# A change to a kernel

A Trainium2 kernel in raw Bass. Each change is traced through the code before it is run; then its result is given, and at the end why.

## The inputs

From the reference program:

~~~python
kernel_name = 'mk_flamingo_gated_d1_seqx_r4_55e778'
~~~

The reference program's inputs, by name, type and shape:

~~~text
x: float32 [4, 512, 512]
itok_BxS_13_99985: int32 [4, 512]
ctx_2048: float32 [4, 512, 512]
g_xattn: float32 [1]
g_ffn: float32 [1]
L0_ffn_gate_w: float32 [1408, 512]
L0_ffn_up_w: float32 [1408, 512]
L0_ffn_down_w: float32 [512, 1408]
L0_ffn_gate_s: float32 [1408]
L0_ffn_up_s: float32 [1408]
L0_ffn_down_s: float32 [512]
~~~

## The kernel

This version passes the check below. Parts that the changes do not touch are left out, as marked.

~~~python
from contextlib import ExitStack
import concourse.bass as bass
from concourse import mybir
from concourse.bass import ds
F32 = mybir.dt.float32
F32R = mybir.dt.float32r
FP16 = mybir.dt.float16
I32 = mybir.dt.int32
U32 = mybir.dt.uint32
ALU = mybir.AluOpType
ACT = mybir.ActivationFunctionType
AX = mybir.AxisListType.X
P = 128
TOKENS = 2048
D = 512
KC = D // P
EXPERTS = 4
VOCAB = 25000
PER_EXPERT = VOCAB // EXPERTS
TILES = TOKENS // P
STEPS = TILES + EXPERTS - 1
CT = TOKENS // P
INTER = 1408
IC = INTER // P
BLOCK = 4
BLOCKS = TILES // BLOCK
PIECE = INTER // 2
# ... lines 28 to 36 stand in the diff
LO_BITS = (1 << 12) - 1
PASSES = [(0, 0), (1, 0), (0, 1)]
CTX_WORDS = EXPERTS * KC * 2 * D
XBUF_WORDS = BLOCK * 2 * D
PREP_AT = {5: 0, 6: 1, 7: 2, 8: 3}
def ring_slot(k):
    return (k + 4) % RING
def row_slot(b, t):
    return (RING + BLOCK * b + t) % ROWS
def down_slot(c):
# ... lines 47 to 52 stand in the diff
    x1_v = scratch[0:TOKENS, :].rearrange("(t p) h -> p t h", p=P)
    with ExitStack() as ctx:
        def sb(name, shape, dt):
            return ctx.enter_context(nc.sbuf_tensor(name, shape, dt))
        def psum(name):
            return ctx.enter_context(nc.psum_tensor(name, [P, D], F32))
        def sem(name):
            return ctx.enter_context(nc.semaphore(name))
# ... lines 61 to 71 left out
        ident = sb("ident", [P, P], F32)
# ... lines 73 to 81 left out
        gg = sb("gg", [P, 2], F32)
        tg = sb("tg", [P, 2], F32)
        gidx = sb("gidx", [P, STEPS], U32)
        sidx = sb("sidx", [P, STEPS], U32)
# ... lines 86 to 91 stand in the diff
        checked = nc.alloc_sbuf_tensor_at("checked", [P, 2, D], I32, offset=spare)
        junk = nc.alloc_sbuf_tensor_at("junk", [P, PIECE], F32, offset=spare + 2 * D * 4)
        low_bits = tmp[:, :].bitcast(I32)
        wgu_bytes = 2 * KC * 2 * INTER * 4
        ctx_in_bytes = EXPERTS * KC * D * 4
        ctx_in = nc.alloc_sbuf_tensor_at("ctx_in", [P, EXPERTS, KC, D], F32,
                                         offset=wgu_base + wgu_bytes - ctx_in_bytes)
        route_at = [wgu_base + 3 * 2 * INTER * 4]
        def rt(name, shape, dt):
            count = 1
            for n in shape[1:]:
                count *= n
            at = route_at[0]
            route_at[0] = (at + count * (2 if dt == FP16 else 4) + 31) // 32 * 32
# ... lines 106 to 144 stand in the diff
        packed = rt("packed", [1, 2], I32)
        bank = [psum(f"bank{n}") for n in range(8)]
        z_ps, y_ps, g_ps, u_ps = bank[0], bank[1], bank[0], bank[1]
# ... lines 148 to 155 left out
        def xbuf(b):
            base = CTX_WORDS - XBUF_WORDS * (b % 2)
            return work[:, ds(base, XBUF_WORDS)]
        def xpart(b, u, s):
            base = CTX_WORDS - XBUF_WORDS * (b % 2)
            return work[:, ds(base + (2 * u + s) * D, D)]
        def hpart(s, last=False):
            if last:
                return hp[0][:, s, :]
            return work[:, CTX_WORDS + (2 + s) * D:CTX_WORDS + (3 + s) * D]
        def ctx_w(e, c, s):
            return work[:, ds(e * (KC * 2 * D) + (c * 2 + s) * D, D)]
        def down_w(c, s):
            return work[:, (c * 2 + s) * D:(c * 2 + s + 1) * D]
        names = """ids_in small_in consts route_pe route_sb route_step tables_ready
            piece_landed piece_hi piece_lo down_hi down_lo x_landed stored rows_a rows_b
            bn_parts bn_mv var_ready rstd_ready xn_ready xt_done xhi_ready xlo_ready
# ... lines 173 to 203 stand in the diff
                sp.dma_start(raw[:, ds(at, 1), :], gu_v[:, ds(row, 1), ds(half_, 1), :])\
                  .then_inc(S["piece_landed"], 16)
            for q in range(RAWS):
                if q:
                    sp.wait_ge(S["piece_landed"], 16 * q)
                piece(q % RAWS, q // 2, q % 2)
            def check_row(c):
                sp.dma_start(checked[:, ds(c % 2, 1), :], dw_v[ds(c, 1)].bitcast(I32)
                             .rearrange("c p h -> p c h")).then_inc(S["check_landed"], 16)
            check_row(0)
            sp.wait_ge(S["check_landed"], 16)
            check_row(1)
            def next_piece(q):
                *at, split, all_before = piece_at(q)
                sp.wait_ge(S["piece_landed"], all_before)
                hold(sp)
# ... lines 220 to 235 stand in the diff
                    at = row_slot(b, 2 * half_)
                    sp.dma_start(rows[:, at:at + 2, :], x1_v[:, t:t + 2, :]).then_inc(landed, 16)
                    if b == 0 and half_ == 0:
                        sp.wait_ge(S["stored"], 16 * 16)
            sp.wait_ge(S["stored"], 16 * (BLOCK + EXPERTS - 1))
# ... lines 241 to 247 left out
            sp.wait_ge(S["down_lo"], IC)
            load_rows(1)
            for b in range(2, BLOCKS):
                sp.wait_ge(S["out_stored"], 16 * BLOCK * (b - 1))
                load_rows(b)
            sp.wait_ge(S["out_stored"], 16 * BLOCK * (BLOCKS - 1))
            for t in range(BLOCK):
# ... lines 255 to 284 stand in the diff
                    .then_inc(S["stored"], 16)
            def inverse_std(m):
                pool.wait_ge(S["var_ready"], m + 1)
                pool.tensor_tensor(rstd[:, 0:1], ve[:, 0:1], half[:, :], ALU.pow)\
                    .then_inc(S["rstd_ready"], 1)
            def first_inverse_std(t):
# ... lines 291 to 325 stand in the diff
                    pool.wait_ge(S["index_now"], 2 * (k - 1))
                    hold(pool)
# ... lines 328 to 331 left out
            for k in range(14, STEPS + 1):
                if k + 2 < STEPS:
                    inverse_std(k + 2)
                elif k < STEPS:
# ... lines 336 to 347 stand in the diff
                        inverse_std(STEPS + BLOCK * (b + 1) + t)
                for u in range(BLOCK):
# ... lines 350 to 359 left out
                        rows[:, row_slot(b, t), :], None).then_inc(done, 16)
        @block.scalar
# ... lines 362 to 373 stand in the diff
            def h_hi(k, last=False):
                act.wait_ge(S["ht_done"], k + 1)
                act.activation(hpart(0, last), ht_ps[:, :], ACT.Copy).then_inc(S["hhi_ready"], 1)
            def silu(k):
                act.wait_ge(S["z_done"], k + 1)
                act.activation(sh[:, :], z_ps[:, :], ACT.Silu).then_inc(S["silu_ready"], 1)
            def piece_hi(q):
                act.wait_ge(S["piece_landed"], 16 * (q + 1))
                act.activation(wgu[:, ds(q // 2, 1), 0, ds(q % 2 * PIECE, PIECE)],
                               raw[:, ds(q % RAWS, 1), :], ACT.Copy).then_inc(S["piece_hi"], 1)
            def piece_sum(q):
# ... lines 385 to 393 stand in the diff
                silu(k)
                x_hi(k + 1, 0, 0)
# ... lines 396 to 434 left out
        def _(dve):
            steps = [0]
            def then(ins):
# ... lines 438 to 523 stand in the diff
                hold(dve)
                dve.bn_aggr(mv[:, 0, :], bn[:, 0, :]).then_inc(S["bn_mv"], 1)
# ... lines 526 to 543 left out
            def first_norm(t):
# ... lines 545 to 548 left out
                dve.tensor_scalar((tmp, xn)[t % 2][:, :], rows[:, row_slot(0, t), :],
                                  mv[:, 1 + t, 0:1], rstd[:, 1 + t:2 + t],
                                  ALU.subtract, ALU.mult).then_inc(S["xn_ready"], 1)
            def x_lo(m, b, u, turned=xt_ps):
                dve.wait_ge(S["xhi_ready"], m + 1)
# ... lines 554 to 560 stand in the diff
            def h_lo(k, last=False):
                dve.wait_ge(S["hhi_ready"], k + 1)
                dve.tensor_tensor(hpart(1, last), ht_ps[:, :], hpart(0, last).bitcast(F32), ALU.subtract)\
                   .then_inc(S["hlo_ready"], 1)
            def update(k):
                at = ring_slot(k)
                dve.wait_ge(S["y_done"], k + 1)
                dve.scalar_tensor_tensor(out=rows[:, ds(at, 1), :], in0=y_ps[:, :].unsqueeze(1),
                                         scalar=tg[:, 0:1], in1=rows[:, ds(at, 1), :],
                                         op0=ALU.mult, op1=ALU.add).then_inc(S["rows_ready"], 1)
            def piece_lo(q):
                dve.wait_ge(S["piece_hi"], q + 1)
                at = ds(q % 2 * PIECE, PIECE)
                dve.tensor_tensor(wgu[:, ds(q // 2, 1), 1, at], raw[:, ds(q % RAWS, 1), :],
                                  wgu[:, ds(q // 2, 1), 0, at].bitcast(F32), ALU.subtract)\
# ... lines 576 to 582 stand in the diff
                   .then_inc(S["bits_done"], 1)
            def step(k):
                h_lo(k - 1)
                norm(k + 1, ring_slot(k + 1))
                landed(k + 2)
                stats(k + 2, ring_slot(k + 2))
                piece_lo(k - 1)
# ... lines 590 to 627 stand in the diff
            first_stats(0)
            hidden(17)
# ... lines 630 to 633 left out
            dve.wait_ge(S["sums_done"], PIECES)
# ... lines 635 to 692 left out
            def add(b, u):
                at = row_slot(b, (u + 2) % BLOCK)
# ... lines 695 to 728 left out
                mlp_block(b)
            mlp_block(BLOCKS - 1, last=True)
# ... lines 731 to 746 stand in the diff
                pe.wait_ge(S["xn_ready"], STEPS + t + 1)
                for c in range(KC):
                    mm = pe.transpose(bank[2 + t][:, c * P:(c + 1) * P],
                                      (tmp, xn)[t % 2][:, c * P:(c + 1) * P], ident[:, :])
                mm.then_inc(S["xt_done"], 1)
            def turn_x(m):
                pe.wait_ge(S["xn_ready"], m + 1)
                if not isinstance(m, int) or m:
                    pe.wait_ge(S["xlo_ready"], m)
# ... lines 756 to 832 stand in the diff
                second_product(17, 2 if empty else 1, e=e_17)
                first_turn_x(2)
                first_turn_x(3)
# ... lines 836 to 842 stand in the diff
            with pe.If(no_18 > 0):
                last_tiles(empty=True)
            with pe.Else():
                last_tiles(empty=False)
            def inner_product(out_ps, b, row, c, passes):
                last = len(passes) * KC - 1
                for n in range(last + 1):
                    (w, s), h = passes[n // KC], n % KC
                    moving = xbuf(b).rearrange("p (u s h j) -> p s h u j", u=BLOCK, s=2, h=KC)[:, s, h]
                    mm = pe.matmul(out_ps[:, :], wgu[:, row + h, w, c * P:(c + 1) * P], moving,
                                   start=n == 0, stop=n == last)
                return mm
            def down_product(b, c, passes):
                pe.wait_ge(S["hlo_ready"], STEPS + IC * b + c + 1)
                pe.wait_ge(S["down_lo"], c + 1)
                for u in range(BLOCK):
# ... lines 859 to 862 left out
                    for n, (w, s) in enumerate(passes):
                        mm = pe.matmul(acc_ps[u][:, :], hslot(c)[:, s, u * P:(u + 1) * P],
# ... lines 865 to 920 left out
~~~

## The check

Each version is built for the chip and then run in the instruction-level simulator with its race detector on. The run must end, and the outputs must be finite and agree with the reference within bounds. A version can fail by a data race, a semaphore race, a deadlock, NaN or inf, wrong values, a read of memory that it has not written, or a refusal by the build. The simulator fills memory that was never written with NaN and refuses most reads of bytes that still belong to an earlier tile.

## Change 1, to the kernel above

~~~diff
--- before.py
+++ after.py
@@ -28,9 +28,9 @@
 PIECES = 2 * KC * 2
 RING = 6
 ROWS = 8
-POOL_LO = 5
-POOL_LO_NEXT = 7
-POOL_LO_LATE = 14
+ROUND = 1.5 * 2 ** 30
+CHECK_AT = 6
+FIRST = 2
 PACKED = 15
 RAWS = 4
 EPS = 1e-5
@@ -47,6 +47,7 @@
     return 2 + (c + 3) % 4
 def build(nc, x, ids, ctxT, g_x, g_f, guT, dwT, gate_s, up_s, down_s, out):
     scratch = nc.dram_tensor("x1_rows", [2 * TOKENS + STEPS * P, D], F32).ap()
+    by_rank = nc.dram_tensor("token_by_rank", [TOKENS, 1], U32).ap()
     ctx_v = ctxT.rearrange("e (c p) f -> e p c f", p=P)
     gu_v = guT.rearrange("(r p) (v n) -> p r v n", p=P, v=2)
     dw_v = dwT.rearrange("(c p) h -> c p h", p=P)
@@ -86,6 +87,8 @@
         oidx = sb("oidx", [P, TILES], U32)
         tiles = sb("tiles", [1, 2, STEPS], I32)
         inow = sb("inow", [P, 2], U32)
+        rank_i = sb("rank_i", [P, CT], U32)
+        token_i = sb("token_i", [P, CT], U32)
         hp = [nc.alloc_sbuf_tensor_at(f"hp{n}", [P, 2, D], F32R, offset=at) for n, at in enumerate(
             (raw_base, raw_base + 2 * D * 4, work_base + IC * 2 * D * 4))]
         spare = work_base + (CTX_WORDS + XBUF_WORDS // 2) * 4
@@ -106,39 +109,36 @@
             assert route_at[0] <= wgu_base + wgu_bytes - ctx_in_bytes
             return nc.alloc_sbuf_tensor_at(name, shape, dt, offset=at)
         ids_i = rt("ids_i", [P, CT], I32)
-        ids_f = rt("ids_f", [P, CT], F32)
-        at_least = rt("at_least", [P, EXPERTS + 1, CT], F32)
-        of = rt("of", [P, EXPERTS, CT], F32)
-        ones_f = rt("ones_f", [P, EXPERTS * CT], F32)
-        seen = rt("seen", [P, EXPERTS, CT], F32)
-        here = rt("here", [P, EXPERTS], F32)
-        here16 = rt("here16", [P, EXPERTS], FP16)
-        tri = rt("tri", [P, P], FP16)
+        bound = rt("bound", [P, EXPERTS - 1, CT], I32)
+        at_least = rt("at_least", [P, EXPERTS + 1, CT], FP16)
+        of = rt("of", [P, EXPERTS, CT], FP16)
+        ones_f = rt("ones_f", [P, EXPERTS * CT], FP16)
+        seen = rt("seen", [P, 1 + EXPERTS * CT], FP16)
+        not_before = rt("not_before", [P, P], FP16)
         ones16 = rt("ones16", [P, P], FP16)
-        before = rt("before", [P, 2, EXPERTS], F32)
-        pad_i = rt("pad_i", [P, EXPERTS], I32)
-        pad = rt("pad", [P, EXPERTS], F32)
-        pad_end = rt("pad_end", [P, EXPERTS], F32)
-        end = rt("end", [P, EXPERTS], F32)
-        small = [rt(f"small{n}", [P, EXPERTS], F32) for n in range(6)]
-        pos = [rt(f"pos{n}", [P, EXPERTS, CT], F32) for n in range(3)]
-        slot = rt("slot", [P, CT], F32)
-        shift = rt("shift", [P, CT], F32)
+        minus16 = rt("minus16", [P, P], FP16)
+        half_tile = rt("half_tile", [P, 2, EXPERTS], FP16)
+        rounded = rt("rounded", [P, EXPERTS], F32)
+        gap = rt("gap", [P, EXPERTS], F32)
+        pad = rt("pad", [1, EXPERTS], F32)
+        pad_end = rt("pad_end", [1, EXPERTS], F32)
+        own_rank = rt("own_rank", [P, EXPERTS, CT], F32)
         rank = rt("rank", [P, CT], F32)
-        place_i = rt("place_i", [P, 2, CT], I32)
-        low_i = rt("low_i", [P, 2, CT], I32)
-        high_i = rt("high_i", [P, 2, CT], I32)
-        low = rt("low", [P, 2, CT], F32)
-        high = rt("high", [P, 2, CT], F32)
-        iota_p = rt("iota_p", [P, P], F32)
-        token = rt("token", [P, CT], F32)
+        slots = [rt(f"slots{n}", [P, CT], F32) for n in range(EXPERTS - 1)]
+        tile_up = rt("tile_up", [P, CT], F32)
+        minus_low = rt("minus_low", [P, CT], FP16)
+        high = rt("high", [P, CT], FP16)
+        rank_up = rt("rank_up", [P, CT], FP16)
+        token = rt("token", [P, CT], FP16)
+        token_0 = rt("token_0", [P, CT], FP16)
+        minus_j = rt("minus_j", [P, P, CT], FP16)
+        is_low = rt("is_low", [P, P, CT], FP16)
+        tile_of = rt("tile_of", [P, STEPS, CT], FP16)
+        is_high = rt("is_high", [P, STEPS, CT], FP16)
+        in_tile = rt("in_tile", [P, 2, STEPS, CT], FP16)
         dump = rt("dump", [P, STEPS], F32)
+        empty = rt("empty", [P, STEPS], F32)
         tile_at = rt("tile_at", [1, STEPS], F32)
-        is_low = [rt(f"is_low{n}", [P, CT, P], FP16) for n in range(2)]
-        is_high = rt("is_high", [P, CT, 3, STEPS], FP16)
-        is_high2 = rt("is_high2", [P, CT, TILES], FP16)
-        table = rt("table", [P, 3, STEPS], F32)
-        empty = rt("empty", [P, 2, STEPS], F32)
         owner = rt("owner", [1, 4, STEPS], F32)
         shifts = rt("shifts", [1, PACKED], I32)
         shifted = rt("shifted", [1, 2, PACKED], I32)
@@ -173,31 +173,28 @@
             z_done y_done silu_ready h_ready ht_done hhi_ready hlo_ready u_done rows_ready
             scaled gates_ready dsb_ready ctx_hi ctx_lo out_stored index_now held
             check_landed bits_done sums_done loose_step loose_ready loose_counted flag_ready
-            acc_done oidx_ready table_loaded""".split()
+            acc_done oidx_ready table_loaded low_ready first_ready rank_ready ranked bits_clear""".split()
         S = {n: sem(n) for n in names}
+        first_landed = [sem(f"first_landed{k}") for k in range(FIRST)]
         ctx_landed = [sem(f"ctx_landed{e}") for e in range(EXPERTS)]
         down_landed = [sem(f"down_landed{n}") for n in range(4)]
         last_stored = [sem(f"last_stored{t}") for t in range(BLOCK)]
         def hold(eng):
             eng.sem_inc(S["held"])
-        def ctx_lo(eng, n):
-            eng.wait_ge(S["ctx_hi"], n + 1)
-            eng.tensor_tensor(ctx_w(n // KC, n % KC, 1), ctx_in[:, n // KC, n % KC, :],
-                              ctx_w(n // KC, n % KC, 0).bitcast(F32), ALU.subtract)\
-               .then_inc(S["ctx_lo"], 1)
         block = ctx.enter_context(nc.Block())
         @block.sync
         def _(sp):
             sp.dma_start(ids_i[:, :], ids).then_inc(S["ids_in"], 16)
             for e in range(EXPERTS):
                 sp.dma_start(ctx_in[:, e], ctx_v[e]).then_inc(ctx_landed[e], 16)
-            sp.wait_ge(S["x_landed"], 16)
             for s, src in enumerate((gate_s, up_s)):
                 sp.dma_start(gs[:, s, :], src).then_inc(S["small_in"], 16)
             sp.wait_ge(S["table_loaded"], 1)
             for s, src in enumerate((g_x, g_f)):
                 sp.dma_start(gg[:, s:s + 1], src.partition_broadcast(P)).then_inc(S["small_in"], 16)
+            sp.wait_ge(first_landed[FIRST - 1], 16)
             sp.dma_start(dsb[:, :], down_s.partition_broadcast(P)).then_inc(S["small_in"], 16)
+            sp.wait_ge(S["x_landed"], 16)
             def piece_at(q):
                 return sp.snap(q % RAWS), sp.snap(q // 2), sp.snap(q % 2), sp.snap(q - RAWS + 1), sp.snap(16 * q)
             def piece(at, row, half_):
@@ -220,16 +217,27 @@
                 sp.wait_ge(S["piece_lo"], split)
                 hold(sp)
                 piece(*at)
-            with sp.Fori(RAWS, RAWS + IC - 2) as q:
+            checks_from = CHECK_AT + RAWS
+            with sp.Fori(RAWS, checks_from) as q:
                 next_piece(q)
-                c, c_before, c_checked = sp.snap(q - 2), sp.snap(16 * (q - 2)), sp.snap(q - 2)
+            with sp.Fori(checks_from, PIECES) as q:
+                next_piece(q)
+                before_q = CHECK_AT + RAWS - 2
+                c, c_before, c_checked = (sp.snap(q - before_q), sp.snap(16 * (q - before_q)),
+                                          sp.snap(q - before_q))
                 sp.wait_ge(S["check_landed"], c_before)
                 hold(sp)
                 sp.wait_ge(S["bits_done"], c_checked)
                 hold(sp)
                 check_row(c)
-            with sp.Fori(RAWS + IC - 2, PIECES) as q:
-                next_piece(q)
+            for c in range(2 + PIECES - checks_from, IC):
+                sp.wait_ge(S["check_landed"], 16 * c)
+                sp.wait_ge(S["bits_done"], c)
+                check_row(c)
+            sp.wait_ge(S["ranked"], 16 * CT)
+            sp.dma_start(oidx[:, :], by_rank.rearrange("(t p) o -> p (t o)", p=P),
+                         allow_slow_non_contiguous=True)\
+              .then_inc(S["oidx_ready"], 16)
             def load_rows(b):
                 for half_, landed in enumerate((S["rows_a"], S["rows_b"])):
                     t = BLOCK * b + 2 * half_
@@ -255,30 +263,47 @@
                 sp.wait_ge(last_stored[t], 16)
         @block.gpsimd
         def _(pool):
+            exact = dict(allow_small_or_imprecise_dtypes=True)
             pool.memset(half[:, :], -0.5).then_inc(S["consts"], 1)
-            pool.memset(ident[:, :], 0.0).then_inc(S["consts"], 1)
+            pool.iota(bound[:, :, :], pattern=[[PER_EXPERT, EXPERTS - 1], [0, CT]], base=PER_EXPERT,
+                      channel_multiplier=0).then_inc(S["consts"], 1)
+            pool.memset(not_before[:, :], -1.0).then_inc(S["consts"], 1)
             pool.memset(ones16[:, :], 1.0).then_inc(S["consts"], 1)
-            pool.wait_ge(S["consts"], 3)
-            pool.affine_select(out=ident[:, :], in_=ident[:, :], compare_op=ALU.not_equal, fill=1.0,
+            pool.memset(minus16[:, :], -1.0).then_inc(S["consts"], 1)
+            pool.memset(half_tile[:, 0, :], (P - 1) / (2 * P)).then_inc(S["consts"], 1)
+            pool.memset(half_tile[:, 1, :], 0.0).then_inc(S["consts"], 1)
+            pool.wait_ge(S["consts"], 7)
+            pool.affine_select(out=not_before[:, :], in_=not_before[:, :], compare_op=ALU.is_ge, fill=0.0,
                                base=0, pattern=[[-1, P]], channel_multiplier=1).then_inc(S["consts"], 1)
-            pool.affine_select(out=tri[:, :], in_=ones16[:, :], compare_op=ALU.is_gt, fill=0.0,
-                               base=0, pattern=[[1, P]], channel_multiplier=-1).then_inc(S["consts"], 1)
-            exact = dict(allow_small_or_imprecise_dtypes=True)
-            pool.iota(iota_p[:, :], pattern=[[1, P]], base=0, channel_multiplier=0, **exact)\
-                .then_inc(S["consts"], 1)
             pool.iota(token[:, :], pattern=[[1, CT]], base=0, channel_multiplier=CT, **exact)\
                 .then_inc(S["consts"], 1)
-            pool.iota(dump[:, :], pattern=[[P, STEPS]], base=TOKENS, channel_multiplier=1, **exact)\
+            pool.iota(minus_j[:, :, :], pattern=[[-1, P], [0, CT]], base=0, channel_multiplier=0, **exact)\
+                .then_inc(S["consts"], 1)
+            pool.iota(tile_of[:, :, :], pattern=[[P, STEPS], [0, CT]], base=0, channel_multiplier=0, **exact)\
+                .then_inc(S["consts"], 1)
+            pool.iota(dump[:, :], pattern=[[P, STEPS]], base=TOKENS + 1, channel_multiplier=1, **exact)\
                 .then_inc(S["consts"], 1)
             pool.iota(tile_at[:, :], pattern=[[P, STEPS]], base=0, channel_multiplier=0, **exact)\
                 .then_inc(S["consts"], 1)
             pool.iota(shifts[:, :], pattern=[[2, PACKED]], base=0, channel_multiplier=0)\
                 .then_inc(S["consts"], 1)
-            pool.wait_ge(S["consts"], 10)
-            def gather(at, index):
+            pool.iota(token_i[:, :], pattern=[[1, CT]], base=0, channel_multiplier=CT)\
+                .then_inc(S["consts"], 1)
+            pool.memset(ident[:, :], 0.0).then_inc(S["consts"], 1)
+            pool.wait_ge(S["consts"], 16)
+            pool.affine_select(out=ident[:, :], in_=ident[:, :], compare_op=ALU.not_equal, fill=1.0,
+                               base=0, pattern=[[-1, P]], channel_multiplier=1).then_inc(S["consts"], 1)
+            pool.memset(low_bits, 0).then_inc(S["bits_clear"], 1)
+            pool.wait_ge(S["consts"], 17)
+            def gather(at, index, landed=S["x_landed"]):
                 pool.indirect_dma_start(
                     rows[:, at, :], None, x, bass.IndirectOffsetOnAxis(ap=index, axis=0))\
-                    .then_inc(S["x_landed"], 16)
+                    .then_inc(landed, 16)
+            def place_tokens(c_from, c_to):
+                for c in range(c_from, c_to):
+                    pool.indirect_dma_start(
+                        by_rank, bass.IndirectOffsetOnAxis(ap=rank_i[:, c:c + 1], axis=0),
+                        token_i[:, c:c + 1], None).then_inc(S["ranked"], 16)
             def store(at, index):
                 pool.indirect_dma_start(
                     scratch, bass.IndirectOffsetOnAxis(ap=index, axis=0), rows[:, at, :], None)\
@@ -291,35 +316,35 @@
                 pool.wait_ge(S["var_ready"], STEPS + t + 2)
                 pool.tensor_tensor(rstd[:, 1 + t:3 + t], ve[:, 1 + t:3 + t],
                                    half[:, :].to_broadcast([P, 2]), ALU.pow).then_inc(S["rstd_ready"], 2)
-            pool.memset(low_bits, 0).then_inc(S["bits_done"], 1)
-            for n in range(POOL_LO):
-                ctx_lo(pool, n)
+            pool.wait_ge(S["first_ready"], 1)
+            gather(ring_slot(0), gidx[:, 0:1], first_landed[0])
             pool.wait_ge(S["tables_ready"], 1)
-            for k in range(5):
-                if k:
-                    pool.wait_ge(S["x_landed"], 16 * k)
-                gather(ring_slot(k), gidx[:, k:k + 1])
-                if k == 0:
-                    for n in range(POOL_LO, POOL_LO_NEXT):
-                        ctx_lo(pool, n)
-                if k == 1:
-                    inverse_std(0)
-                if k == 2:
-                    for n in range(POOL_LO_LATE, EXPERTS * KC):
-                        ctx_lo(pool, n)
-                    inverse_std(1)
+            gather(ring_slot(1), gidx[:, 1:2], first_landed[1])
+            gather(ring_slot(2), gidx[:, 2:3])
+            inverse_std(0)
+            pool.wait_ge(S["rank_ready"], 1)
+            place_tokens(0, 2)
+            inverse_std(1)
+            pool.wait_ge(S["x_landed"], 16)
+            gather(ring_slot(3), gidx[:, 3:4])
+            place_tokens(2, 5)
             inverse_std(2)
+            pool.wait_ge(S["x_landed"], 16 * 2)
+            gather(ring_slot(4), gidx[:, 4:5])
+            place_tokens(5, 9)
             inverse_std(3)
-            pool.wait_ge(S["x_landed"], 16 * 5)
+            pool.wait_ge(S["x_landed"], 16 * 3)
             gather(ring_slot(5), gidx[:, 5:6])
+            place_tokens(9, 13)
             pool.wait_ge(S["tables_ready"], 2)
             pool.wait_ge(S["rows_ready"], 1)
             store(ring_slot(0), sidx[:, 0:1])
+            place_tokens(13, CT)
             with pool.Fori(0, 2) as i:
                 for j in range(RING):
                     k = 2 + RING * i + j
                     inverse_std(k + 2)
-                    pool.wait_ge(S["x_landed"], 16 * (k + 4))
+                    pool.wait_ge(S["x_landed"], 16 * (k + 4 - FIRST))
                     pool.tensor_copy(inow[:, 0:1], gidx[:, ds(k + 4, 1)]).then_inc(S["index_now"], 1)
                     pool.wait_ge(S["stored"], 16 * (k - 1))
                     pool.tensor_copy(inow[:, 1:2], sidx[:, ds(k - 1, 1)]).then_inc(S["index_now"], 1)
@@ -336,12 +361,12 @@
                     first_inverse_std(2 * (k + 2 - STEPS))
                 if k + 4 < STEPS:
                     pool.wait_ge(S["stored"], 16 * (k - 1))
-                    pool.wait_ge(S["x_landed"], 16 * (k + 4))
+                    pool.wait_ge(S["x_landed"], 16 * (k + 4 - FIRST))
                     gather(ring_slot(k + 4), gidx[:, k + 4:k + 5])
                 pool.wait_ge(S["stored"], 16 * (k - 1))
                 pool.wait_ge(S["rows_ready"], k)
                 store(ring_slot(k - 1), sidx[:, k - 1:k])
-            pool.wait_ge(S["oidx_ready"], 1)
+            pool.wait_ge(S["oidx_ready"], 16)
             for b in range(BLOCKS):
                 if b + 1 < BLOCKS:
                     for t in range(BLOCK):
@@ -362,12 +387,10 @@
         def _(act):
             act.wait_ge(S["consts"], 1)
             act.activation(gg[:, 0:1], half[:, :], ACT.Silu).then_inc(S["table_loaded"], 1)
-            for e in range(EXPERTS):
+            def ctx_hi(e):
                 act.wait_ge(ctx_landed[e], 16)
                 for c in range(KC):
                     act.activation(ctx_w(e, c, 0), ctx_in[:, e, c, :], ACT.Copy).then_inc(S["ctx_hi"], 1)
-            act.wait_ge(S["small_in"], 16 * 5)
-            act.activation(tg[:, :], gg[:, :], ACT.Tanh).then_inc(S["gates_ready"], 1)
             def x_hi(m, b, u, turned=xt_ps):
                 act.wait_ge(S["xt_done"], m + 1)
                 act.activation(xpart(b, u, 0), turned[:, :], ACT.Copy).then_inc(S["xhi_ready"], 1)
@@ -385,9 +408,14 @@
                 act.wait_ge(S["piece_lo"], q + 1)
                 act.activation(junk[:, :], wgu[:, ds(q // 2, 1), 1, ds(q % 2 * PIECE, PIECE)].bitcast(F32),
                                ACT.Abs, accum_out=lo_sums[:, ds(q, 1)]).then_inc(S["sums_done"], 1)
+            for e in range(EXPERTS - 1):
+                ctx_hi(e)
             x_hi(0, 0, 0)
+            ctx_hi(EXPERTS - 1)
             silu(0)
             x_hi(1, 0, 0)
+            act.wait_ge(S["small_in"], 16 * 5)
+            act.activation(tg[:, :], gg[:, :], ACT.Tanh).then_inc(S["gates_ready"], 1)
             with act.Fori(1, PIECES + 1) as k:
                 h_hi(k - 1)
                 piece_hi(k - 1)
@@ -438,86 +466,82 @@
                 steps[0] += 1
                 ins.then_inc(S["route_step"], 1)
                 dve.wait_ge(S["route_step"], steps[0])
+            def over_tile(a):
+                return a[:, :].unsqueeze(1).to_broadcast([P, STEPS, CT])
             dve.memset(at_least[:, 0, :], 1.0)
             dve.memset(at_least[:, EXPERTS, :], 0.0)
+            dve.memset(seen[:, 0:1], 0.0)
             dve.memset(ones_f[:, :], 1.0)
+            dve.wait_ge(S["consts"], 2)
             dve.wait_ge(S["ids_in"], 16)
-            then(dve.tensor_copy(ids_f[:, :], ids_i[:, :]))
-            for e in range(1, EXPERTS):
-                ins = dve.tensor_scalar(at_least[:, e, :], ids_f[:, :], float(PER_EXPERT * e), None,
-                                        ALU.is_ge)
-            then(ins)
-            then(dve.tensor_tensor(of[:, :, :], at_least[:, 0:EXPERTS, :], at_least[:, 1:EXPERTS + 1, :],
-                                   ALU.subtract))
-            dve.tensor_tensor_scan(seen[:, :, :].rearrange("p e c -> p (e c)"), ones_f[:, :],
-                                   of[:, :, :].rearrange("p e c -> p (e c)"), 0.0, ALU.mult, ALU.add)
-            then(dve.tensor_reduce(here[:, :], of[:, :, :], AX, ALU.add))
-            dve.tensor_copy(here16[:, :], here[:, :]).then_inc(S["route_sb"], 1)
+            then(dve.tensor_tensor(at_least[:, 1:EXPERTS, :],
+                                   ids_i[:, :].unsqueeze(1).to_broadcast([P, EXPERTS - 1, CT]),
+                                   bound[:, :, :], ALU.is_ge))
+            dve.tensor_tensor(of[:, :, :], at_least[:, 0:EXPERTS, :], at_least[:, 1:EXPERTS + 1, :],
+                              ALU.subtract).then_inc(S["route_sb"], 1)
+            dve.wait_ge(S["route_sb"], 1)
+            dve.tensor_tensor_scan(seen[:, 1:], ones_f[:, :], of[:, :, :].rearrange("p e c -> p (e c)"), 0.0,
+                                   ALU.mult, ALU.add).then_inc(S["route_sb"], 1)
+            count_up, count = bank[2][:, 0:EXPERTS], bank[2][:, EXPERTS:2 * EXPERTS]
             dve.wait_ge(S["route_pe"], 1)
-            then(dve.tensor_copy(before[:, :, :].rearrange("p a e -> p (a e)"), bank[2][:, 0:2 * EXPERTS]))
-            then(dve.tensor_scalar(pad_i[:, :], before[:, 1, :], float(P - 1), None, ALU.add))
-            then(dve.tensor_scalar(pad_i[:, :], pad_i[:, :], -P, None, ALU.bitwise_and))
-            then(dve.tensor_copy(pad[:, :], pad_i[:, :]))
-            dve.tensor_tensor_scan(pad_end[:, :], ones_f[:, 0:EXPERTS], pad[:, :], 0.0, ALU.mult, ALU.add)
-            then(dve.tensor_tensor_scan(end[:, :], ones_f[:, 0:EXPERTS], before[:, 1, :], 0.0,
-                                        ALU.mult, ALU.add))
-            pad_start, start, offset, prior, first, gap = small
-            dve.tensor_tensor(pad_start[:, :], pad_end[:, :], pad[:, :], ALU.subtract)
-            dve.tensor_tensor(start[:, :], end[:, :], before[:, 1, :], ALU.subtract)
-            then(dve.tensor_tensor(prior[:, :], seen[:, :, CT - 1], here[:, :], ALU.subtract))
-            dve.tensor_tensor(gap[:, :], pad_start[:, :], start[:, :], ALU.subtract)
-            then(dve.tensor_tensor(offset[:, :], before[:, 0, :], pad_start[:, :], ALU.add))
-            then(dve.scalar_tensor_tensor(out=first[:, :], in0=offset[:, :], scalar=-1.0,
-                                          in1=prior[:, :], op0=ALU.add, op1=ALU.subtract))
-            def by_token(a):
-                return a[:, :].unsqueeze(2).to_broadcast([P, EXPERTS, CT])
-            then(dve.tensor_tensor(pos[0][:, :, :], seen[:, :, :], by_token(first), ALU.add))
-            dve.tensor_tensor(pos[1][:, :, :], pos[0][:, :, :], of[:, :, :], ALU.mult)
-            then(dve.tensor_tensor(pos[2][:, :, :], of[:, :, :], by_token(gap), ALU.mult))
-            dve.tensor_reduce(slot[:, :], pos[1][:, :, :].rearrange("p e c -> p c e"), AX, ALU.add)
-            then(dve.tensor_reduce(shift[:, :], pos[2][:, :, :].rearrange("p e c -> p c e"), AX, ALU.add))
-            dve.tensor_copy(place_i[:, 0, :], slot[:, :])
-            then(dve.tensor_tensor(rank[:, :], slot[:, :], shift[:, :], ALU.subtract))
-            then(dve.tensor_copy(place_i[:, 1, :], rank[:, :]))
-            dve.tensor_scalar(low_i[:, :, :], place_i[:, :, :], P - 1, None, ALU.bitwise_and)
-            then(dve.tensor_scalar(high_i[:, :, :], place_i[:, :, :], 7, None, ALU.logical_shift_right))
-            dve.tensor_copy(low[:, :, :], low_i[:, :, :])
-            then(dve.tensor_copy(high[:, :, :], high_i[:, :, :]))
+            then(dve.tensor_scalar(rounded[:, :], count_up, (P + 1) / 2, ROUND, ALU.max, ALU.add))
+            dve.wait_ge(S["route_pe"], 2)
+            then(dve.tensor_tensor(own_rank[:, :, :], of[:, :, :], bank[3][:, 0:EXPERTS * CT]
+                                   .rearrange("p (e c) -> p e c", e=EXPERTS), ALU.mult))
+            dve.scalar_tensor_tensor(out=gap[:, :], in0=rounded[:, :], scalar=ROUND, in1=count,
+                                     op0=ALU.subtract, op1=ALU.subtract)
+            then(dve.tensor_reduce(rank[:, :], own_rank[:, :, :].rearrange("p e c -> p c e"), AX, ALU.add))
+            before_gap = rank
+            for e in range(EXPERTS - 1):
+                then(dve.scalar_tensor_tensor(out=slots[e][:, :], in0=at_least[:, 1 + e, :],
+                                              scalar=gap[:, e:e + 1], in1=before_gap[:, :],
+                                              op0=ALU.mult, op1=ALU.add))
+                before_gap = slots[e]
+            slot = before_gap
             dve.wait_ge(S["consts"], 10)
-            def per(a, n):
-                return a.unsqueeze(2).to_broadcast([P, CT, n])
-            def across(n):
-                return iota_p[:, 0:n].unsqueeze(1).to_broadcast([P, CT, n])
-            then(dve.tensor_tensor(is_high[:, :, 0, :], per(high[:, 0, :], STEPS), across(STEPS),
-                                   ALU.is_equal))
-            dve.tensor_tensor(is_high[:, :, 1, :], is_high[:, :, 0, :], per(token[:, :], STEPS), ALU.mult)
-            dve.tensor_tensor(is_high[:, :, 2, :], is_high[:, :, 0, :], per(rank[:, :], STEPS), ALU.mult)
-            for c in (slice(0, CT // 2), slice(CT // 2, CT)):
-                dve.tensor_tensor(is_low[0][:, c, :], per(low[:, 0, :], P)[:, c, :], across(P)[:, c, :],
-                                  ALU.is_equal).then_inc(S["route_sb"], 1)
-            dve.tensor_scalar(owner[:, 0, :], tile_at[:, :], pad_end[0:1, 0:1], None, ALU.is_ge)
-            then(dve.tensor_scalar(owner[:, 1, :], tile_at[:, :], pad_end[0:1, 1:2], None, ALU.is_ge))
-            then(dve.tensor_tensor(owner[:, 0, :], owner[:, 0, :], owner[:, 1, :], ALU.add))
-            then(dve.scalar_tensor_tensor(out=owner[:, 2, :], in0=tile_at[:, :],
-                                          scalar=pad_end[0:1, 2:3], in1=owner[:, 0, :],
-                                          op0=ALU.is_ge, op1=ALU.add))
-            dve.wait_ge(S["route_pe"], 2)
-            dve.tensor_copy(gidx[:, :], bank[3][:, STEPS:2 * STEPS]).then_inc(S["tables_ready"], 1)
-            dve.tensor_scalar(owner[:, 3, :], tile_at[:, :], pad_end[0:1, 3:4], None, ALU.is_ge)
-            then(dve.tensor_copy(table[:, :, :].rearrange("p a k -> p (a k)"), bank[3][:, 0:3 * STEPS]))
+            then(dve.tensor_scalar(tile_up[:, :], slot[:, :], -(P - 1) / 2, ROUND, ALU.add, ALU.add))
+            then(dve.scalar_tensor_tensor(out=minus_low[:, :], in0=tile_up[:, :], scalar=ROUND,
+                                          in1=slot[:, :], op0=ALU.subtract, op1=ALU.subtract))
+            dve.scalar_tensor_tensor(out=token_0[:, :], in0=tile_up[:, :], scalar=ROUND, in1=token[:, :],
+                                     op0=ALU.is_equal, op1=ALU.mult)
+            for h in (slice(0, CT // 2), slice(CT // 2, CT)):
+                dve.tensor_tensor(is_low[:, :, h],
+                                  minus_low[:, h].unsqueeze(1).to_broadcast([P, P, CT // 2]),
+                                  minus_j[:, :, h], ALU.is_equal).then_inc(S["low_ready"], 1)
+            dve.wait_ge(S["consts"], 17)
+            dve.tensor_scalar(high[:, :], tile_up[:, :], -ROUND, None, ALU.add)
+            then(dve.tensor_scalar(rank_up[:, :], rank[:, :], 1.0, None, ALU.add))
+            dve.tensor_scalar(pad[:, :], rounded[0:1, :], -ROUND, None, ALU.add)
+            then(dve.tensor_tensor(is_high[:, :, :], over_tile(high), tile_of[:, :, :], ALU.is_equal))
+            dve.tensor_tensor_scan(pad_end[:, :], at_least[0:1, 0, 0:EXPERTS], pad[:, :], 0.0,
+                                   ALU.mult, ALU.add)
+            dve.tensor_tensor(in_tile[:, 0, :, :], is_high[:, :, :], over_tile(token), ALU.mult)
+            dve.tensor_tensor(in_tile[:, 1, :, :], is_high[:, :, :], over_tile(rank_up), ALU.mult)\
+               .then_inc(S["route_sb"], 1)
+            dve.wait_ge(S["route_pe"], 3)
+            dve.tensor_copy(gidx[:, 0:1], bank[4][:, 0:1]).then_inc(S["first_ready"], 1)
+            dve.wait_ge(S["route_sb"], 3)
+            then(dve.tensor_scalar(owner[:, 0, :], tile_at[:, :], pad_end[0:1, 0:1], None, ALU.is_ge))
+            then(dve.scalar_tensor_tensor(out=owner[:, 1, :], in0=tile_at[:, :], scalar=pad_end[0:1, 1:2],
+                                          in1=owner[:, 0, :], op0=ALU.is_ge, op1=ALU.add))
+            dve.scalar_tensor_tensor(out=owner[:, 2, :], in0=tile_at[:, :], scalar=pad_end[0:1, 2:3],
+                                     in1=owner[:, 1, :], op0=ALU.is_ge, op1=ALU.add)
+            then(dve.tensor_scalar(owner[:, 3, :], tile_at[:, :], pad_end[0:1, 3:4], None, ALU.is_ge))
+            of_slot = bank[5][:, 0:2 * STEPS]
+            dve.wait_ge(S["route_pe"], 4)
+            dve.tensor_copy(gidx[:, 1:STEPS], of_slot[:, 1:STEPS]).then_inc(S["tables_ready"], 1)
             dve.tensor_copy(tiles[:, :, :], owner[:, 2:4, :])
-            then(dve.tensor_scalar(empty[:, 0, :], table[:, 0, :], -1.0, 1.0, ALU.mult, ALU.add))
+            then(dve.scalar_tensor_tensor(out=empty[:, :], in0=of_slot[:, STEPS:], scalar=0.0,
+                                          in1=dump[:, :], op0=ALU.is_equal, op1=ALU.mult))
             for i in range(2):
                 dve.tensor_tensor(shifted[:, i, :], tiles[:, 0, 1 - i:1 - i + PACKED], shifts[:, :],
                                   ALU.logical_shift_left)
-            then(dve.tensor_tensor(empty[:, 1, :], empty[:, 0, :], dump[:, :], ALU.mult))
-            dve.tensor_tensor(sidx[:, :], empty[:, 1, :], table[:, 2, :], ALU.add)\
-               .then_inc(S["tables_ready"], 1)
+            dve.scalar_tensor_tensor(out=sidx[:, :], in0=empty[:, :], scalar=-1.0, in1=of_slot[:, STEPS:],
+                                     op0=ALU.add, op1=ALU.add).then_inc(S["tables_ready"], 1)
+            dve.tensor_copy(rank_i[:, :], rank[:, :]).then_inc(S["rank_ready"], 1)
+            dve.wait_ge(S["rank_ready"], 1)
             dve.tensor_reduce(packed[:, :], shifted[:, :, :], AX, ALU.bitwise_xor)\
                .then_inc(S["tables_ready"], 1)
-            dve.tensor_tensor(is_low[1][:, :, :], per(low[:, 1, :], P), across(P), ALU.is_equal)
-            dve.tensor_tensor(is_high2[:, :, :], per(high[:, 1, :], TILES), across(TILES), ALU.is_equal)\
-               .then_inc(S["route_step"], 1)
             def stats(m, at):
                 dve.bn_stats(bn[:, 0, :], rows[:, ds(at, 1), :]).then_inc(S["bn_parts"], 1)
                 dve.wait_ge(S["bn_parts"], m + 1)
@@ -554,7 +578,10 @@
                 dve.tensor_tensor(xpart(b, u, 1), turned[:, :], xpart(b, u, 0).bitcast(F32), ALU.subtract)\
                    .then_inc(S["xlo_ready"], 1)
             def landed(k):
-                dve.wait_ge(S["x_landed"], 16 * (k + 1))
+                if isinstance(k, int) and k < FIRST:
+                    dve.wait_ge(first_landed[k], 16)
+                else:
+                    dve.wait_ge(S["x_landed"], 16 * (k + 1 - FIRST))
             def hidden(k):
                 dve.wait_ge(S["silu_ready"], k + 1)
                 dve.tensor_tensor(sh[:, :], z_ps[:, :], sh[:, :], ALU.mult).then_inc(S["h_ready"], 1)
@@ -576,7 +603,8 @@
                    .then_inc(S["piece_lo"], 1)
             def check(c):
                 dve.wait_ge(S["check_landed"], 16 * (c + 1))
-                dve.wait_ge(S["bits_done"], c + 1)
+                dve.wait_ge(S["bits_done"], c)
+                hold(dve)
                 dve.scalar_tensor_tensor(out=low_bits.unsqueeze(1), in0=checked[:, ds(c % 2, 1), :],
                                          scalar=LO_BITS, in1=low_bits.unsqueeze(1),
                                          op0=ALU.bitwise_and, op1=ALU.bitwise_or)\
@@ -590,38 +618,42 @@
                 hidden(k)
                 x_lo(k + 1, 0, 0)
                 update(k - 1)
+            def ctx_lo(n_from, n_to):
+                for n in range(n_from, n_to):
+                    e, c = n // KC, n % KC
+                    dve.wait_ge(S["ctx_hi"], n + 1)
+                    dve.tensor_tensor(ctx_w(e, c, 1), ctx_in[:, e, c, :], ctx_w(e, c, 0).bitcast(F32),
+                                      ALU.subtract).then_inc(S["ctx_lo"], 1)
+            ctx_lo(0, 3)
             landed(0)
             stats(0, ring_slot(0))
-            dve.wait_ge(S["route_step"], steps[0] + 1)
-            dve.tensor_tensor(is_high2[:, :, :], is_high2[:, :, :], per(token[:, :], TILES), ALU.mult)\
-               .then_inc(S["route_sb"], 1)
-            dve.wait_ge(S["ctx_lo"], POOL_LO_NEXT)
+            ctx_lo(3, 4)
             norm(0, ring_slot(0))
-            ctx_lo(dve, 7)
-            ctx_lo(dve, 8)
+            ctx_lo(4, 6)
             x_lo(0, 0, 0)
-            ctx_lo(dve, 9)
-            ctx_lo(dve, 10)
             landed(1)
             stats(1, ring_slot(1))
-            ctx_lo(dve, 11)
+            ctx_lo(6, 7)
             norm(1, ring_slot(1))
-            ctx_lo(dve, 12)
-            ctx_lo(dve, 13)
+            ctx_lo(7, 9)
             hidden(0)
             x_lo(1, 0, 0)
             landed(2)
             stats(2, ring_slot(2))
+            ctx_lo(9, 10)
             dve.wait_ge(S["gates_ready"], 1)
-            with dve.Fori(1, IC + 1) as k:
+            step(1)
+            ctx_lo(10, 13)
+            step(2)
+            ctx_lo(13, 16)
+            with dve.Fori(3, CHECK_AT) as k:
                 step(k)
-                check(k - 1)
-            dve.wait_ge(S["route_pe"], 3)
-            dve.tensor_copy(oidx[:, :], bank[4][:, 0:TILES]).then_inc(S["oidx_ready"], 1)
-            dve.wait_ge(S["bits_done"], IC + 1)
+            dve.wait_ge(S["bits_clear"], 1)
+            with dve.Fori(CHECK_AT, PIECES + 1) as k:
+                step(k)
+                check(k - CHECK_AT)
+            dve.wait_ge(S["bits_done"], IC)
             dve.tensor_reduce(loose[:, 1:2], low_bits, AX, ALU.max).then_inc(S["loose_step"], 1)
-            with dve.Fori(IC + 1, PIECES + 1) as k:
-                step(k)
             h_lo(16)
             norm(18, ring_slot(18))
             dve.wait_ge(S["rows_a"], 16)
@@ -731,16 +763,29 @@
             finish(BLOCKS - 1)
         @block.tensor
         def _(pe):
-            pe.wait_ge(S["consts"], 9)
+            def per_expert(first):
+                return seen[:, first:first + (EXPERTS - 1) * CT + 1:CT].unsqueeze(1).to_broadcast([P, 2, EXPERTS])
+            counts = bank[2][:, 0:2 * EXPERTS].rearrange("p (a e) -> p a e", a=2)
+            pe.wait_ge(S["consts"], 8)
+            pe.matmul(counts, ones16[:, :], half_tile[:, :, :], start=True, stop=False)
             pe.wait_ge(S["route_sb"], 1)
-            pe.matmul(bank[2][:, 0:EXPERTS], tri[:, :], here16[:, :], start=True, stop=True)
-            pe.matmul(bank[2][:, EXPERTS:2 * EXPERTS], ones16[:, :], here16[:, :], start=True, stop=True)\
-              .then_inc(S["route_pe"], 1)
+            so_far = bank[3][:, 0:EXPERTS * CT]
+            pe.matmul(so_far, not_before[:, :], of[:, :, :].rearrange("p e c -> p (e c)"),
+                      start=True, stop=False)
+            pe.wait_ge(S["route_sb"], 2)
+            pe.matmul(counts, minus16[:, :], per_expert(0), start=False, stop=False)
+            pe.matmul(counts, ones16[:, :], per_expert(CT), start=False, stop=True).then_inc(S["route_pe"], 1)
+            pe.matmul(so_far, ones16[:, :], seen[:, 1:], start=False, stop=True).then_inc(S["route_pe"], 1)
             for c in range(CT):
                 if c % (CT // 2) == 0:
-                    pe.wait_ge(S["route_sb"], 2 + c // (CT // 2))
-                mm = pe.matmul(bank[3][:, 0:3 * STEPS], is_low[0][:, c, :],
-                               is_high[:, c, :, :].rearrange("p a k -> p (a k)"),
+                    pe.wait_ge(S["low_ready"], 1 + c // (CT // 2))
+                mm = pe.matmul(bank[4][:, 0:1], is_low[:, :, c], token_0[:, c:c + 1],
+                               start=c == 0, stop=c == CT - 1)
+            mm.then_inc(S["route_pe"], 1)
+            pe.wait_ge(S["route_sb"], 3)
+            for c in range(CT):
+                mm = pe.matmul(bank[5][:, 0:2 * STEPS], is_low[:, :, c],
+                               in_tile[:, :, :, c].rearrange("p a k -> p (a k)"),
                                start=c == 0, stop=c == CT - 1)
             mm.then_inc(S["route_pe"], 1)
             def first_turn_x(t):
@@ -756,77 +801,70 @@
                 for c in range(KC):
                     mm = pe.transpose(xt_ps[:, c * P:(c + 1) * P], xn[:, c * P:(c + 1) * P], ident[:, :])
                 mm.then_inc(S["xt_done"], 1)
-            def expert_product(out_ps, part, e):
+            def expert_product(out_ps, part, e, hi_ready, lo_ready, ctx_ready=None):
                 last = len(PASSES) * KC - 1
                 for n in range(last + 1):
                     (s, w), c = PASSES[n // KC], n % KC
+                    if n == 0:
+                        pe.wait_ge(*hi_ready)
+                    if n == KC:
+                        pe.wait_ge(*lo_ready)
+                    if n == 2 * KC and ctx_ready:
+                        pe.wait_ge(S["ctx_lo"], ctx_ready)
                     mm = pe.matmul(out_ps[:, :], part(s)[:, c * P:(c + 1) * P], ctx_w(e, c, w),
                                    start=n == 0, stop=n == last)
                 return mm
             def expert(k):
                 return pe.value_load(tiles[0:1, 0, ds(k, 1)], min_val=0, max_val=EXPERTS - 1)
-            def first_product(k, e=None):
+            def first_product(k, e=None, ctx_ready=None):
                 e = expert(k) if e is None else e
-                expert_product(z_ps, lambda s: xpart(0, 0, s), e).then_inc(S["z_done"], 1)
+                expert_product(z_ps, lambda s: xpart(0, 0, s), e, (S["xhi_ready"], k + 1),
+                               (S["xlo_ready"], k + 1), ctx_ready).then_inc(S["z_done"], 1)
             def turn_h(k):
                 pe.wait_ge(S["h_ready"], k + 1)
                 for c in range(KC):
                     mm = pe.transpose(ht_ps[:, c * P:(c + 1) * P], sh[:, c * P:(c + 1) * P], ident[:, :])
                 mm.then_inc(S["ht_done"], 1)
             def second_product(k, tiles_done=1, e=None):
-                expert_product(y_ps, lambda s: hpart(s, last=isinstance(k, int) and k == STEPS - 1),
-                               expert(k) if e is None else e).then_inc(S["y_done"], tiles_done)
-            def before_first(k):
-                pe.wait_ge(S["xlo_ready"], k + 1)
-            def before_second(k):
-                pe.wait_ge(S["hlo_ready"], k + 1)
+                e = expert(k) if e is None else e
                 if not isinstance(k, int) or k:
                     pe.wait_ge(S["rows_ready"], k)
-            pe.wait_ge(S["route_sb"], 4)
-            for c in range(CT):
-                mm = pe.matmul(bank[4][:, 0:TILES], is_low[1][:, c, :], is_high2[:, c, :],
-                               start=c == 0, stop=c == CT - 1)
-            mm.then_inc(S["route_pe"], 1)
+                expert_product(y_ps, lambda s: hpart(s, last=isinstance(k, int) and k == STEPS - 1), e,
+                               (S["hhi_ready"], k + 1), (S["hlo_ready"], k + 1))\
+                    .then_inc(S["y_done"], tiles_done)
             pe.wait_ge(S["tables_ready"], 3)
-            e_0 = expert(0)
             these, ones_before = [pe.value_load(packed[0:1, i:i + 1], min_val=0, max_val=4 ** PACKED - 1)
                                   for i in range(2)]
-            e_0_split = pe.snap(KC * e_0 + KC)
             turn_x(0)
-            before_first(0)
-            pe.wait_ge(S["ctx_lo"], e_0_split)
-            hold(pe)
-            first_product(0, e_0)
+            first_product(0, 0, ctx_ready=KC)
             turn_x(1)
             turn_h(0)
-            pe.wait_ge(S["ctx_lo"], EXPERTS * KC)
-            def expert_step(k, e=None, e_before=None):
-                before_first(k)
-                first_product(k, e)
+            def expert_step(k, e=None, e_before=None, ctx_ready=None):
+                first_product(k, e, ctx_ready)
                 turn_x(k + 1)
-                before_second(k - 1)
                 second_product(k - 1, e=e_before)
                 turn_h(k)
-            with pe.Fori(1, PACKED + 1) as k:
+            def experts_at(k):
                 by = pe.snap(2 * (k - 1))
-                expert_step(k, *(pe.snap((word >> by) & (EXPERTS - 1), min_val=0, max_val=EXPERTS - 1)
-                                 for word in (these, ones_before)))
+                return [pe.snap((word >> by) & (EXPERTS - 1), min_val=0, max_val=EXPERTS - 1)
+                        for word in (these, ones_before)]
+            for k in range(1, EXPERTS):
+                expert_step(k, *experts_at(k), ctx_ready=KC * (k + 1))
+            with pe.Fori(EXPERTS, PACKED + 1) as k:
+                expert_step(k, *experts_at(k))
             expert_step(PACKED + 1)
-            before_first(17)
             first_product(17)
             turn_x(18)
-            before_second(16)
             second_product(16)
             turn_h(17)
             first_turn_x(0)
             first_turn_x(1)
-            before_first(18)
             def last_tiles(empty):
                 if empty:
+                    pe.wait_ge(S["xlo_ready"], STEPS)
                     pe.sem_inc(S["z_done"], 1)
                 else:
                     first_product(18)
-                before_second(17)
                 pe.wait_ge(S["loose_ready"], 1)
                 pe.matmul(ht_ps[0:1, 0:1], loose[:, 3:4], half[:, :], start=True, stop=True)\
                   .then_inc(S["loose_counted"], 1)
@@ -836,7 +874,6 @@
                 pe.wait_ge(S["flag_ready"], 1)
                 turn_h(18)
                 if not empty:
-                    before_second(18)
                     second_product(18)
             e_17 = expert(17)
             no_18 = pe.value_load(tiles[0:1, 1, STEPS - 1:STEPS], min_val=0, max_val=1)
~~~

### Trace

1. Hunks, in order.
 - Constants: `ROUND`, `CHECK_AT=6`, `FIRST=2` replace the Pool ctx split.
 - New DRAM `by_rank`, new SBUF `rank_i`, `token_i`.
 - Routing tensors rebuilt, mostly FP16, over `wgu`.
 - New semaphores `low_ready first_ready rank_ready ranked bits_clear` and `first_landed[0..1]`.
 - Sync: order of small loads, later check rows, `oidx` by DMA.
 - Pool: new consts, gathers on split semaphores, 16 scatters.
 - ACT: `ctx_hi(3)` and Tanh later.
 - DVE: new routing over banks 2 to 5, all `ctx_lo`, checks at k=6..16.
 - PE: new matmuls, finer waits, expert 0 fixed for step 0, `before_second` gone.

2. Routing space. The start is 3*11264 = 33792 and the limit 90112-32768 = 57344, leaving 23552 bytes. The large tensors are `minus_j` 4096, `is_low` 4096, `in_tile` 1216, `tile_of` and `is_high` 608 each; the rest is about 3.5 KB. The total is near 14 KB and fits.

3. `consts` values. half 1, bound 2, not_before 3, ones16 4, minus16 5, half_tile 6 and 7, select 8, token 9, minus_j 10, tile_of 11, dump 12, tile_at 13, shifts 14, token_i 15, ident 16, select 17. DVE waits 2 for `bound`, 10 for `token` and `minus_j`, 17 for `tile_of`, `dump`, `tile_at`. PE waits 8 for its four operands. All match. The in-place ident select waits 16.

4. Counts in bank 2. `half_tile` is 127/256, exact in FP16, and 128 of them make 63.5. `per_expert(0)` takes seen columns 0,16,32,48 and `per_expert(16)` takes 16,32,48,64 of 65. Their difference is the count, so columns 0..3 hold count+63.5 and 4..7 the count. One start and one stop; the interleaved `so_far` group is in bank 3, so no `has_written` bits are cleared across groups.

5. Rounding. 1.5*2^30 has an ulp of 128. Count 128 gives 191.5, rounded to 128; 129 gives 192.5, rounded to 256; 0 becomes 64.5, rounded to 128. Each expert has at least one tile. Does that exceed 19 steps? With one expert empty: 1 + (16+2) = 19. It fits, and tile 0 always belongs to expert 0, which supports `first_product(0, 0, ...)`; expert(k) <= k follows too.

6. Rank. `not_before` keeps -1 where p >= j, so output j is minus the `of` sum over p >= j. Adding `seen` summed over all partitions leaves the tokens of lower experts, lower columns, then lower partitions: a unique 0-based rank. The order inside an expert is changed, but `token_i` = 16p+c is scattered by the same rank. `slot` adds gap[e] for each expert below the token's own, giving the padded start.

7. Slot split. slot-63.5: 0 and 127 round to 0, 128 (64.5) to 128, 255 (191.5) to 128. `minus_low` is -(slot mod 128), matched against `minus_j` 0..-127. `tile_of` reaches 2304, a multiple of 128, exact in FP16; `rank_up` reaches 2048, exact; token reaches 2047, exact. `sidx` is rank_up-1, or dump-1 = 2048+p+128k when empty, inside 4096+2432 rows.

8. DVE read-after-write on its own engine. The Trainium skill says that same-engine order alone does not make this safe. `of` follows `then`; scan waits `route_sb` 1; `gap` is read after the following `then`; `pad_end` is guarded by `route_sb` 3; `shifted` is guarded by `rank_ready` before the xor; `tiles` and `empty` precede a `then`. `token_0` precedes the increments of `low_ready`. No gap shows.

9. `route_pe`: counts 1, so_far 2, bank 4 3, bank 5 4. DVE waits 1, 2, 3, 4 before reading each bank. PE reuses banks only after `tables_ready` 3, past every DVE read. No DVE instruction here reads two PSUM tensors; `gap` and `sidx` each take one.

10. Gathers. 0 and 1 use their own semaphores, 2 raises `x_landed` to 16. Waits 16, 32, 48 precede gathers 3, 4, 5, and the loop at k=2 waits 64 before gather 6. DVE `landed(2)` is 16, `landed(3)` is 32. Later k+4 = 18 waits 16*16, the sixteen gathers 2..17. Scatters total 16*16 on `ranked`, and Sync waits the full 256 before reading `by_rank`; oidx[p,t] = by_rank[128t+p]. Pool waits `oidx_ready` 16.

11. Startup cycle? Sync's small loads need `table_loaded` and gather 1, neither needing Tanh. `inverse_std(1)` needs stats(1), after x_lo(0), which needs turn_x(0) and rstd 0; rstd 0 is already issued. `inverse_std(2)` needs stats(2), whose gather is already out. `inverse_std(3)` needs gather 3, issued before it. Nothing loops.

12. Context weights. The removed wait was ctx_lo for e_0 and then for all. Products now read hi parts behind `xhi_ready`: `ctx_hi` 0..2 precede x_hi(0), `ctx_hi(3)` precedes x_hi(1). Step k uses expert <= k, so k=1,2 need only the first three. Low parts wait 4, 8, 12, 16; DVE has 6 before x_lo(0), 10 before step(1), 13 before step(2), 16 before k=3. hidden(2) needs 12 and has 13. `ctx_lo(10,13)` needs ctx_hi(3), whose ACT turn depends only on x_hi(0). No deadlock.

13. PE reuse. second_product(k-1) waits `rows_ready` k-1, `hhi_ready` k, `hlo_ready` k; turn_h(k) follows it, so ht_ps is free. turn_x still waits `xlo_ready`. Reading the hi half before lo is done is covered by its own ACT wait.

14. Check rows. DVE handles c=0..10 at k=6..16. Sync q=10 loads c=2 after `check_landed` 32 and `bits_done` 2; DVE reaches 2 at k=7, needing rows 0,1 only. q=15 loads c=7 at bits 7, met at k=12. The tail loads 8, 9, 10. Piece q=10 waits piece_lo 7. DVE never needs a piece behind such a wait. The first check waits `bits_clear`, and the final reduce waits 11.

15. `last_tiles`: the removed `before_second(17)` waited `hlo_ready` 18 before the matmul into ht_ps[0:1,0:1]. What orders h_lo(17)'s read now? Only `loose_ready`, which DVE gives in lines left out after hidden(17). The position of h_lo(17) is not printed, so this stays open.

16. Unrolled steps k=1..3 call `pe.snap(2 * (k - 1))` on a Python int. No printed line shows a snap of a plain int; nothing printed refuses it. FP16 scan output holds at most 16, exact; whether the builder objects is not shown.

17. Overlay. wgu row 3 is first written by piece 6 at k=7, after the tables are consumed; `rank_i` and `token_i` live outside it. ctx_in, from row 5, is last read before DVE step 3.

18. Weighing: every printed count and value closes. The riskiest access is the flag matmul into ht_ps, with `pe.wait_ge(S["loose_ready"], 1)` as the line expected to close it. The forecast is a pass, with a race there as the main doubt.

Verdict before the run: it passes the check (chance of passing: 70 in 100).

### Result

The version passed the check. It also gave the right result on a Trainium2 chip.

## Why change 1 passed

A near version failed with a data race:

~~~text
RaceCondition: Single-core race (core 0)
READ(pad_end_68) without proper synchronization with prior op WRITE(pad_end_68) which is DVE instruction #24, but this READ is only synchronized with DVE instructions through #23.
Prior Instruction I-1153 : DVE TensorScalarPtr wait:S[route_step]>=11 out=[dt.float32@pad_end_68_set:[[4, 1], [1, 4]]] in=[dt.float16@at_least_57_set:[[80, 1], [1, 4]], 0, dt.float32@pad_67_set:[[4, 1], [1, 4]]] op0=AluOpType.mult reverse0=False op1=AluOpType.add reverse1=False apply_transpose=False is_tensor_scalar_addr=False is_scalar_tensor_tensor=True is_tensor_tensor_scan=True negate_second_output=False 
[cut]
~~~

From that version to this one:

~~~diff
--- before.py
+++ after.py
@@ -521,4 +521,5 @@
             dve.wait_ge(S["route_pe"], 3)
             dve.tensor_copy(gidx[:, 0:1], bank[4][:, 0:1]).then_inc(S["first_ready"], 1)
+            dve.wait_ge(S["route_sb"], 3)
             then(dve.tensor_scalar(owner[:, 0, :], tile_at[:, :], pad_end[0:1, 0:1], None, ALU.is_ge))
             then(dve.scalar_tensor_tensor(out=owner[:, 1, :], in0=tile_at[:, :], scalar=pad_end[0:1, 1:2],
~~~

The weak point is the `pad_end` scan. It carries no increment, and its first readers are DVE's own `owner` compares.

The last `then` before the scan is on `is_high`, the eleventh, which matches the message's `wait:S[route_step]>=11`. After the scan come the two `in_tile` multiplies, and the second raises `route_sb` to 3.

`dve.wait_ge(S["route_pe"], 3)` does not cover the scan. That count comes from the bank 4 product, which needs `low_ready` 2, raised before the scan is issued.

The near version lacked only `dve.wait_ge(S["route_sb"], 3)`. Its message says the `pad_end` read is synchronized through DVE #23 while the write is #24. The reader is likely the `owner[:, 0, :]` compare, since the printed message is cut before it.

With the wait, the compare follows the completion of the later `in_tile` multiply on the in-order engine, and so the scan.

The deciding rule is in the Trainium skill and the message agrees: the DRAIN does not make a same-engine read-after-write safe, and here, with no explicit drain between, the read needs a semaphore. The skill also measured that one intervening DVE op removed the stale read, and several stand here. Whether the near version would go wrong on a chip is not run.

The trace in hindsight. Step 8 decided it: "`pad_end` is guarded by `route_sb` 3".

Step 14 is false in "DVE never needs a piece behind such a wait". Piece 11 is issued after the c=2 waits and is needed at k=12. It is safe because `bits_done` reaches 2 at k=7. Likewise piece 15 stands behind `bits_done` 6, met at k=11, and is needed at k=16.

Step 15 rested on left-out lines and step 16 on unknown builder behaviour, as did the FP16 scan doubt. The result settles that the build accepts both forms and that the simulator found no race at the `ht_ps` flag matmul. The line that orders it stays unprinted.

Step 18 named that matmul as riskiest, while the near version's race was at `pad_end`.

To carry over. When a rewritten DVE chain drops increments from some instructions, find for each result the later same-engine increment that its first reader waits on. Check that a cross-engine wait standing in between really descends from a point after the write.
